# A change to a kernel

A Trainium2 kernel in raw Bass. Each change is traced through the code before it is run; then its result is given, and at the end why.

## The reference

~~~python
import numpy as np
import jax
import jax.numpy as jnp
def _softmax(x, axis=-1):
    return jax.nn.softmax(x, axis=axis)
def _gelu(x):
    return jax.nn.gelu(x, approximate=True)
def _silu(x):
    return jax.nn.silu(x)
def _sigmoid(x):
    return jax.nn.sigmoid(x)
def _layernorm(x, axis=-1, eps=1e-05):
    m = jnp.mean(x, axis=axis, keepdims=True)
    v = jnp.var(x, axis=axis, keepdims=True)
    return (x - m) / jnp.sqrt(v + eps)
def _scatter_add(tgt, idx, src, axis=0):
    return tgt.at[idx].add(src)
def _segment_sum(src, seg, n):
    return jax.ops.segment_sum(src, seg, n)
kernel_name = 'mk_adj_resnorm_d1_adj_r2_2c1de7'
def setup_inputs(seed: int=0):
    np.random.seed(seed)
    _w = jnp.asarray
    def _rec_inputs():
        import jax
        import jax.numpy as jnp
        _gk = jax.random.key(seed)
        x = -0.000929 + 1 * jax.random.normal(jax.random.fold_in(_gk, 1), (8192, 128), jnp.float32)
        _a = jax.random.bernoulli(jax.random.fold_in(_gk, 2), 0.000244141, (8192, 8192))
        _a = jnp.logical_or(_a, jnp.eye(8192, dtype=bool))
        _af = _a.astype(jnp.float32)
        _af = _af * jax.random.uniform(jax.random.fold_in(_gk, 3), (8192, 8192), jnp.float32, 0.05, 1)
        adj = _af
        return (x, adj)
    x, adj = _rec_inputs()
    def _L0_gnn_setup():
        import jax, jax.numpy as jnp
        import numpy as np
        N = 4096
        F_IN = 128
        F_OUT = 128
        key = jax.random.key(seed)
        k1, k2, k3, k4 = jax.random.split(key, 4)
        x = jax.random.normal(k1, (N, F_IN), dtype=jnp.float32)
        adjacency = jax.random.uniform(k2, (N, N), dtype=jnp.float32)
        W = jax.random.normal(k3, (F_OUT, F_IN), dtype=jnp.float32) * (1.0 / np.sqrt(F_IN))
        b = jax.random.normal(k4, (F_OUT,), dtype=jnp.float32) * 0.01
        return {'x': x, 'adjacency': adjacency, 'W': W, 'b': b}
    _L0_gnn_all = _L0_gnn_setup()
    _L0_gnn_in = {k: v for k, v in _L0_gnn_all.items() if k in ('W', 'b')}
    del _L0_gnn_all
    return {'x': x, 'adj': adj, 'L0_gnn_W': _L0_gnn_in['W'], 'L0_gnn_b': _L0_gnn_in['b']}
def reference(x, adj, L0_gnn_W, L0_gnn_b):
    import jax
    import jax.numpy as jnp
    def _L0_gnn_ref(x, adjacency, W, b):
        import jax, jax.numpy as jnp
        import numpy as np
        N = 4096
        F_IN = 128
        F_OUT = 128
        a_hat = adjacency + jnp.eye(adjacency.shape[0], dtype=adjacency.dtype)
        dinv = jnp.sum(a_hat, axis=1) ** (-0.5)
        a_norm = dinv[:, None] * a_hat * dinv[None, :]
        support = x @ W.T + b
        return a_norm @ support
    x = _layernorm(x + _L0_gnn_ref(x, adj, L0_gnn_W, L0_gnn_b), axis=-1)
    return x
_drawn_inputs = setup_inputs
def setup_inputs(seed=0):
    import zlib
    import numpy as np
    out = dict(_drawn_inputs(seed))
    spreads = {}
    factors = {'L0_gnn_b': 6.437}
    for name, (base, spread) in spreads.items():
        noise = np.random.default_rng([zlib.crc32(name.encode()), seed]).standard_normal(out[name].shape)
        drawn = base * np.exp(spread * noise) if base else spread * noise
        out[name] = jnp.asarray(drawn.astype(out[name].dtype))
    for name, factor in factors.items():
        out[name] = (out[name] * factor).astype(out[name].dtype)
    return out
~~~

## The kernel

This version passes the check below.

~~~python
from contextlib import ExitStack
import concourse.bass as bass
from concourse import mybir
F32 = mybir.dt.float32
F32R = mybir.dt.float32r
BF16 = mybir.dt.bfloat16
ALU = mybir.AluOpType
ACT = mybir.ActivationFunctionType
AX_X = mybir.AxisListType.X
P = 128
T = 4
CH = T * P
U = 4
RING = U
RRING = U
FIN = 4
V = 1
EPS = 1e-5
def runs(first, end):
    trips = max(end - first, 0) // U
    looped = trips if trips > 1 else 0
    return ([(first, looped)] if looped else []) + [(k, 0) for k in range(first + looped * U, end)]
def each(eng, spans, body):
    for base, trips in spans:
        if trips:
            with eng.Fori(0, trips) as q:
                for i in range(base, base + U):
                    body(i, q)
        else:
            body(base, 0)
def resnorm_gnn(nc, x, adj, W, b, out):
    N, F = x.shape
    G = N // CH
    assert F == P and tuple(adj.shape) == (N, N) and N % CH == 0 and G > 2 * U
    LAST = G - 1
    def unit_row(g):
        return g * g
    def unit_d(g):
        return g * g + g
    def unit_c(g):
        return g * g + g + 1
    def l_before(g):
        return g * (g - 1) // 2
    def summed_before(g):
        return g * (g + 1) // 2
    def r_count(g):
        return G - 1 - g
    def r_before(g):
        return sum(r_count(h) for h in range(g))
    x_g = x.rearrange("(g t p) f -> g p t f", p=P, t=T)
    out_g = out.rearrange("(g t p) f -> g p t f", p=P, t=T)
    def group(ap, g):
        return ap[g] if isinstance(g, int) else ap[bass.ds(g, 1)].rearrange("a p t f -> (a p) t f")
    def chunk(g, c):
        return adj[bass.ds(g * CH, CH), bass.ds(c * CH, CH)].rearrange("(t p) c -> p t c", p=P)
    with ExitStack() as ctx:
        def sb(name, shape, dtype=F32):
            return ctx.enter_context(nc.sbuf_tensor(name, shape, dtype))
        def sem(name):
            return ctx.enter_context(nc.semaphore(name))
        def bank(name, n):
            return ctx.enter_context(nc.psum_tensor(name, [P, n, CH], F32))
        ring = sb("ring", [P, RING, T, CH])
        r_ring = sb("r_ring", [P, RRING, T, CH])
        support = sb("support", [P, G, T, F])
        y_acc = sb("y_acc", [P, G, CH])
        a_hi = sb("a_hi", [P, T, CH], F32R)
        a_lo = sb("a_lo", [P, T, CH], F32R)
        l_hi = sb("l_hi", [P, 2, T, F], F32R)
        l_lo = sb("l_lo", [P, 2, T, F], F32R)
        d_hi = sb("d_hi", [P, 2, T, F], F32R)
        d_lo = sb("d_lo", [P, 2, T, F], F32R)
        unused = sb("unused", [P, T - V, CH], BF16)
        part = sb("part", [P, 2, T, G])
        row_sum = sb("row_sum", [P, 2, T])
        deg = sb("deg", [P, G, T])
        dinv = sb("dinv", [P, G, T])
        neg_half = sb("neg_half", [P, T])
        ident = sb("ident", [P, P])
        w_rows = sb("w_rows", [P, F])
        w_t = sb("w_t", [P, F])
        ones = sb("ones", [1, P])
        bias = sb("bias", [1, F])
        x_rows = sb("x_rows", [P, 2, T, F])
        x_t = sb("x_t", [P, 2, CH])
        y_last = sb("y_last", [P, 2, CH])
        x_res = sb("x_res", [P, FIN, T, F])
        z = sb("z", [P, FIN, T, F])
        stats = sb("stats", [P, 2, T, 6])
        halves = sb("halves", [P, FIN, 3, T])
        diff_sq = sb("diff_sq", [P, T])
        diff_var = sb("diff_var", [P, T])
        half_var = sb("half_var", [P, T])
        var_eps = sb("var_eps", [P, T])
        neg_mean = sb("neg_mean", [P, T])
        rstd = sb("rstd", [P, FIN, T])
        shift = sb("shift", [P, FIN, T])
        y_out = sb("y_out", [P, 2, T, F])
        ps_t = bank("ps_t", T)
        ps_row = bank("ps_row", 1)
        ps_col = bank("ps_col", 2)
        ps_fin = bank("ps_fin", 1)
        const_in = sem("const_in")
        x_in = [sem(f"x_in{k}") for k in range(2)]
        ring_in = [sem(f"ring_in{k}") for k in range(RING)]
        r_in = [sem(f"r_in{k}") for k in range(RRING)]
        res_in = [sem(f"res_in{k}") for k in range(FIN)]
        stored = [sem(f"stored{k}") for k in range(2)]
        zeroed = sem("zeroed")
        const_set = sem("const_set")
        wt_done = sem("wt_done")
        wt_copied = sem("wt_copied")
        xt_done = sem("xt_done")
        xt_copied = sem("xt_copied")
        sup_done = sem("sup_done")
        sup_copied = sem("sup_copied")
        trans_done = sem("trans_done")
        hi_done = sem("hi_done")
        lo_done = sem("lo_done")
        mm_done = sem("mm_done")
        ld_sum_v = sem("ld_sum_v")
        ld_sum_a = sem("ld_sum_a")
        r_sum_v = sem("r_sum_v")
        r_sum_a = sem("r_sum_a")
        row_summed = sem("row_summed")
        deg_ready = sem("deg_ready")
        dinv_ready = sem("dinv_ready")
        ds_ready = sem("ds_ready")
        d_hi_ready = sem("d_hi_ready")
        d_lo_ready = sem("d_lo_ready")
        l_hi_ready = sem("l_hi_ready")
        l_lo_ready = sem("l_lo_ready")
        row_saved = sem("row_saved")
        col_added = sem("col_added")
        y_turned = sem("y_turned")
        y_read = sem("y_read")
        pool_step = sem("pool_step")
        z_scaled = sem("z_scaled")
        z_ready = sem("z_ready")
        stats_step = sem("stats_step")
        stats_ready = sem("stats_ready")
        scale_ready = sem("scale_ready")
        normed = sem("normed")
        block = ctx.enter_context(nc.Block())
        def ring_at(s0, i):
            return (s0 + i) % RING
        def ring_landed(eng, s0, i, q):
            eng.wait_ge(ring_in[ring_at(s0, i)], (q + ((s0 + i) // RING + 1)) * 16)
        def r_landed(eng, n0, i, q):
            eng.wait_ge(r_in[(n0 + i) % RRING], (q + ((n0 + i) // RRING + 1)) * 16)
        @block.sync
        def _(sp):
            def load_ring(g, c, s0, i, q, summed):
                if not isinstance(summed, int) or summed > 0:
                    sp.wait_ge(ld_sum_v, summed)
                    sp.wait_ge(ld_sum_a, summed)
                if s0 + i >= RING:
                    sp.wait_ge(trans_done, (q * U + (s0 + i - RING + 1)) * T)
                slot = ring_at(s0, i)
                sp.dma_start(ring[:, slot], chunk(g, c)).then_inc(ring_in[slot], 16)
            def load_ld(g):
                def body(i, q):
                    n = summed_before(g) + (i - RING + 1 if i >= RING else 0)
                    need = q * U + n if i >= RING else n
                    load_ring(g, q * U + i, unit_row(g), i, q, need)
                return body
            def load_c(g):
                def body(i, q):
                    load_ring(q * U + i, g, unit_c(g), i, q, summed_before(g) + min(max(g + 2 + i - RING, 0), g + 1))
                return body
            def load_r(g):
                def body(i, q):
                    n0 = r_before(g)
                    if n0 + i >= RRING:
                        sp.wait_ge(r_sum_v, q * U + (n0 + i - RRING + 1))
                        sp.wait_ge(r_sum_a, q * U + (n0 + i - RRING + 1))
                    slot = (n0 + i) % RRING
                    sp.dma_start(r_ring[:, slot], chunk(g, q * U + (i + g + 1))).then_inc(r_in[slot], 16)
                return body
            sp.dma_start(w_rows[:], W).then_inc(const_in, 16)
            sp.dma_start(bias[:], b.rearrange("(a f) -> a f", a=1)).then_inc(const_in, 16)
            load_ld(0)(0, 0)
            each(sp, [(k, 0) for k in range(RRING)] + runs(RRING, r_count(0)), load_r(0))
            for g in range(G):
                if g > 0:
                    each(sp, [(k, 0) for k in range(1, min(g, RING))] + runs(RING, g), load_ld(g))
                    load_ld(g)(g, 0)
                both = min(g, r_count(g + 1)) if g < LAST else 0
                peeled = min(g, RING)
                each(sp, [(k, 0) for k in range(min(both, RING))] + runs(RING, both),
                     lambda i, q: (load_c(g)(i, q), load_r(g + 1)(i, q)))
                each(sp, [(k, 0) for k in range(both, peeled)] + runs(max(both, peeled), g), load_c(g))
                if g < LAST:
                    load_ld(g + 1)(0, 0)
                    each(sp, runs(both, r_count(g + 1)), load_r(g + 1))
        @block.gpsimd
        def _(pool):
            nc.gpsimd.memset(ident[:], 0.0).then_inc(zeroed, 1)
            nc.gpsimd.memset(ones[:], 1.0).then_inc(const_set, 1)
            nc.gpsimd.memset(neg_half[:], -0.5).then_inc(const_set, 1)
            pool.wait_ge(zeroed, 1)
            nc.gpsimd.affine_select(out=ident[:], in_=ident[:], compare_op=ALU.not_equal, fill=1.0, base=0,
                                    pattern=[[-1, P]], channel_multiplier=1).then_inc(const_set, 1)
            pool.wait_ge(const_set, 3)
            for g in range(G):
                def stage_lo(i, q):
                    slot = (l_before(g) + i) % 2
                    pool.wait_ge(l_hi_ready, q * U + (l_before(g) + i + 1))
                    nc.gpsimd.tensor_tensor(l_lo[:, slot],
                                            support[:, bass.ds(q * U + i, 1)].rearrange("p a t f -> p (a t) f"),
                                            l_hi[:, slot].bitcast(F32), ALU.subtract).then_inc(l_lo_ready, 1)
                each(pool, runs(0, g), stage_lo)
                pool.wait_ge(deg_ready, g + 1)
                nc.gpsimd.tensor_tensor(dinv[:, g], deg[:, g], neg_half[:], ALU.pow).then_inc(dinv_ready, 1)
                pool.wait_ge(dinv_ready, g + 1)
                if g == 0:
                    pool.wait_ge(sup_copied, G)
                nc.gpsimd.tensor_tensor(support[:, g], support[:, g],
                                        dinv[:, g].unsqueeze(2).to_broadcast([P, T, F]), ALU.mult)\
                  .then_inc(ds_ready, 1)
            def add_x(e):
                row, slot = (e - 1) % G, e % FIN
                pool.wait_ge(y_read, e + 1)
                nc.gpsimd.tensor_tensor(z[:, slot], z[:, slot], dinv[:, row].unsqueeze(2).to_broadcast([P, T, F]),
                                        ALU.mult).then_inc(z_scaled, 1)
                pool.wait_ge(z_scaled, e + 1)
                pool.wait_ge(res_in[slot], (e // FIN + 1) * 16)
                nc.gpsimd.tensor_tensor(z[:, slot], z[:, slot], x_res[:, slot], ALU.add).then_inc(z_ready, 1)
            def scale(e):
                slot = e % FIN
                pool.wait_ge(stats_ready, e + 1)
                if e >= FIN:
                    pool.wait_ge(normed, e - FIN + 1)
                if e >= 1:
                    pool.wait_ge(scale_ready, e)
                nc.gpsimd.tensor_scalar(neg_mean[:], halves[:, slot, 0], -0.5, None, ALU.mult).then_inc(pool_step, 1)
                nc.gpsimd.tensor_scalar(half_var[:], halves[:, slot, 2], 1.0 / F, EPS, ALU.mult, ALU.add)\
                  .then_inc(pool_step, 1)
                nc.gpsimd.tensor_tensor(diff_sq[:], halves[:, slot, 1], halves[:, slot, 1], ALU.mult)\
                  .then_inc(pool_step, 1)
                pool.wait_ge(pool_step, 6 * e + 3)
                nc.gpsimd.tensor_scalar(diff_var[:], diff_sq[:], 0.25, None, ALU.mult).then_inc(pool_step, 1)
                pool.wait_ge(pool_step, 6 * e + 4)
                nc.gpsimd.tensor_tensor(var_eps[:], diff_var[:], half_var[:], ALU.add).then_inc(pool_step, 1)
                pool.wait_ge(pool_step, 6 * e + 5)
                nc.gpsimd.tensor_tensor(rstd[:, slot], var_eps[:], neg_half[:], ALU.pow).then_inc(pool_step, 1)
                pool.wait_ge(pool_step, 6 * e + 6)
                nc.gpsimd.tensor_tensor(shift[:, slot], neg_mean[:], rstd[:, slot], ALU.mult).then_inc(scale_ready, 1)
            for e in range(G):
                add_x(e)
                if e >= 1:
                    scale(e - 1)
            scale(G - 1)
        @block.scalar
        def _(act):
            def load_x(i, q, slot):
                act.dma_start(x_rows[:, slot], group(x_g, q * U + i)).then_inc(x_in[slot], 16)
            load_x(0, 0, 0)
            load_x(1, 0, 1)
            act.wait_ge(wt_done, 1)
            nc.scalar.copy(w_t[:], ps_fin[:, 0, 0:F]).then_inc(wt_copied, 1)
            def copy_support(i, q, more):
                slot = i % 2
                act.wait_ge(xt_done, q * U + i + 1)
                if i >= 2:
                    act.wait_ge(sup_done, q * U + (i - 1))
                nc.scalar.copy(x_t[:, slot], ps_t[:, slot]).then_inc(xt_copied, 1)
                if more:
                    load_x(i + 2, q, slot)
                act.wait_ge(sup_done, q * U + i + 1)
                nc.scalar.copy(support[:, bass.ds(q * U + i, 1)].rearrange("p a t f -> p (a t f)"),
                               ps_t[:, 2 + slot]).then_inc(sup_copied, 1)
            each(act, [(0, 0), (1, 0)] + runs(2, G - 2), lambda i, q: copy_support(i, q, True))
            copy_support(G - 2, 0, False)
            copy_support(G - 1, 0, False)
            def part_at(g, c, t):
                return part[:, g % 2, t, bass.ds(c, 1)]
            def sum_share(chunk_in, g, c, summed, before, q):
                if not isinstance(before, int) or before > 0:
                    act.wait_ge(summed, before)
                for t in range(V, T):
                    done = nc.scalar.activation(unused[:, t - V], chunk_in[:, t], ACT.Copy,
                                                accum_out=part_at(g, c, t))
                done.then_inc(summed, 1)
            def sum_ld(g, i, q):
                ring_landed(act, unit_row(g), i, q)
                other = r_before(g + 1)
                if other:
                    act.wait_ge(r_sum_a, other)
                sum_share(ring[:, ring_at(unit_row(g), i)], g, q * U + i, ld_sum_a, q * U + (summed_before(g) + i), q)
            def sum_r(g):
                def body(i, q):
                    n0 = r_before(g)
                    r_landed(act, n0, i, q)
                    if g > 0:
                        act.wait_ge(ld_sum_a, summed_before(g))
                    sum_share(r_ring[:, (n0 + i) % RRING], g, q * U + (i + g + 1), r_sum_a, q * U + (n0 + i), q)
                return body
            def stage_hi(g, i, q):
                if i + l_before(g) >= 2:
                    last = (unit_row(g) + i - 1) if i >= 2 else unit_d(g - 1)
                    act.wait_ge(mm_done, (q * U + last) * T)
                if i == 0:
                    act.wait_ge(ds_ready, g)
                nc.scalar.copy(l_hi[:, (l_before(g) + i) % 2],
                               support[:, bass.ds(q * U + i, 1)].rearrange("p a t f -> p (a t) f"))\
                  .then_inc(l_hi_ready, 1)
            def evac(s0, i, q, j):
                act.wait_ge(trans_done, (q * U + (s0 + i)) * T + (j + 1))
                if s0 + i >= 1:
                    act.wait_ge(mm_done, (q * U + (s0 + i - 1)) * T + (j + 1))
                nc.scalar.copy(a_hi[:, j], ps_t[:, j]).then_inc(hi_done, 1)
            def unit(s0, i, q, more=True, between=None):
                evac(s0, i, q, 2)
                evac(s0, i, q, 3)
                if between:
                    between()
                if more:
                    evac(s0, i + 1, q, 0)
                    evac(s0, i + 1, q, 1)
            def unit_l(g):
                def body(i, q):
                    sum_ld(g, i + 1, q)
                    unit(unit_row(g), i, q, True, lambda: stage_hi(g, i + 1, q))
                return body
            def split_ds(g):
                act.wait_ge(ds_ready, g + 1)
                if g >= 2:
                    act.wait_ge(mm_done, unit_row(g - 1) * T)
                nc.scalar.copy(d_hi[:, g % 2], support[:, g]).then_inc(d_hi_ready, 1)
            each(act, runs(0, r_count(0)), sum_r(0))
            evac(0, 0, 0, 0)
            evac(0, 0, 0, 1)
            for g in range(G):
                if g == 0:
                    sum_ld(0, 0, 0)
                else:
                    sum_ld(g, 0, 0)
                    stage_hi(g, 0, 0)
                    each(act, runs(0, g - 1), unit_l(g))
                    sum_ld(g, g, 0)
                    unit(unit_row(g), g - 1, 0)
                split_ds(g)
                unit(unit_d(g), 0, 0)
                act.wait_ge(mm_done, (unit_d(g) + 1) * T)
                nc.scalar.copy(y_acc[:, g] if g < LAST else y_last[:, 0], ps_row[:, 0]).then_inc(row_saved, 1)
                if g < LAST:
                    both = min(g, r_count(g + 1))
                    each(act, runs(0, both), lambda i, q: (unit(unit_c(g), i, q), sum_r(g + 1)(i, q)))
                    each(act, runs(both, g), lambda i, q: unit(unit_c(g), i, q))
                    each(act, runs(both, r_count(g + 1)), sum_r(g + 1))
            def fin_row(i, q):
                return LAST if (isinstance(q, int) and i == 0) else q * U + (i - 1)
            def load_res(i, q):
                slot = i % FIN
                act.dma_start(x_res[:, slot], group(x_g, fin_row(i, q))).then_inc(res_in[slot], 16)
            def norm(i, q, more):
                slot = i % FIN
                act.wait_ge(scale_ready, q * U + i + 1)
                if i >= 2:
                    act.wait_ge(stored[i % 2], (q * (U // 2) + (i - 2) // 2 + 1) * 16)
                for t in range(T):
                    done = nc.scalar.activation(y_out[:, i % 2, t], z[:, slot, t], ACT.Identity,
                                                bias=shift[:, slot, t:t + 1], scale=rstd[:, slot, t:t + 1])
                done.then_inc(normed, 1)
                if more:
                    load_res(i + FIN, q)
                act.wait_ge(normed, q * U + i + 1)
                act.dma_start(group(out_g, fin_row(i, q)), y_out[:, i % 2]).then_inc(stored[i % 2], 16)
            for e in range(FIN):
                load_res(e, 0)
            s0 = unit_c(LAST)
            LAG = 3
            for k in range(LAG + 2):
                unit(s0, k, 0)
                if k >= LAG:
                    norm(k - LAG, 0, True)
            each(act, runs(LAG + 2, LAST - 1),
                 lambda i, q: (unit(s0, i, q), norm(i - LAG, q, True)))
            unit(s0, LAST - 1, 0, False)
            for e in range(LAST - 1 - LAG, G):
                norm(e, 0, e + FIN < G)
            act.wait_ge(stored[0], G // 2 * 16)
            act.wait_ge(stored[1], G // 2 * 16)
        @block.vector
        def _(dve):
            def sum_ld(g, i, q):
                ring_landed(dve, unit_row(g), i, q)
                nc.vector.tensor_reduce(part[:, g % 2, 0:V, bass.ds(q * U + i, 1)].rearrange("p t a -> p (t a)"),
                                        ring[:, ring_at(unit_row(g), i), 0:V], AX_X, ALU.add).then_inc(ld_sum_v, 1)
            def sum_r(g):
                def body(i, q):
                    n0 = r_before(g)
                    r_landed(dve, n0, i, q)
                    nc.vector.tensor_reduce(
                        part[:, g % 2, 0:V, bass.ds(q * U + (i + g + 1), 1)].rearrange("p t a -> p (t a)"),
                        r_ring[:, (n0 + i) % RRING, 0:V], AX_X, ALU.add).then_inc(r_sum_v, 1)
                return body
            def lo(s0, i, q, j):
                dve.wait_ge(hi_done, (q * U + (s0 + i)) * T + (j + 1))
                nc.vector.tensor_tensor(a_lo[:, j], ps_t[:, j], a_hi[:, j].bitcast(F32), ALU.subtract)\
                  .then_inc(lo_done, 1)
            def unit(s0, i, q, more=True, between=None):
                lo(s0, i, q, 2)
                lo(s0, i, q, 3)
                if between:
                    between()
                if more:
                    lo(s0, i + 1, q, 0)
                    lo(s0, i + 1, q, 1)
            def unit_l(g):
                def body(i, q):
                    sum_ld(g, i + 1, q)
                    unit(unit_row(g), i, q)
                return body
            def total(g):
                dve.wait_ge(ld_sum_v, summed_before(g + 1))
                dve.wait_ge(ld_sum_a, summed_before(g + 1))
                dve.wait_ge(r_sum_v, r_before(g + 1))
                dve.wait_ge(r_sum_a, r_before(g + 1))
                nc.vector.tensor_reduce(row_sum[:, g % 2], part[:, g % 2], AX_X, ALU.add).then_inc(row_summed, 1)
                dve.wait_ge(row_summed, g + 1)
                nc.vector.tensor_scalar(deg[:, g], row_sum[:, g % 2], 1.0, None, ALU.add).then_inc(deg_ready, 1)
            def split_ds(g):
                dve.wait_ge(d_hi_ready, g + 1)
                nc.vector.tensor_tensor(d_lo[:, g % 2], support[:, g], d_hi[:, g % 2].bitcast(F32), ALU.subtract)\
                  .then_inc(d_lo_ready, 1)
            def add_c(g):
                def body(i, q):
                    n = l_before(g) + i
                    dve.wait_ge(mm_done, (q * U + (unit_c(g) + i + 1)) * T)
                    rows = y_acc[:, bass.ds(q * U + i, 1)].rearrange("p a c -> p (a c)")
                    to = rows if g < LAST else y_last[:, (i + 1) % 2]
                    nc.vector.tensor_tensor(to, rows, ps_col[:, n % 2], ALU.add).then_inc(col_added, 1)
                return body
            each(dve, runs(0, r_count(0)), sum_r(0))
            lo(0, 0, 0, 0)
            lo(0, 0, 0, 1)
            for g in range(G):
                sum_ld(g, 0, 0)
                if g == 0:
                    total(g)
                else:
                    each(dve, runs(0, g - 1), unit_l(g))
                    sum_ld(g, g, 0)
                    unit(unit_row(g), g - 1, 0, True, lambda: total(g))
                split_ds(g)
                unit(unit_d(g), 0, 0)
                if g > 0:
                    dve.wait_ge(row_saved, g)
                    dve.wait_ge(col_added, l_before(g))
                if g < LAST:
                    both = min(g, r_count(g + 1))
                    each(dve, runs(0, both),
                         lambda i, q: (unit(unit_c(g), i, q), add_c(g)(i, q), sum_r(g + 1)(i, q)))
                    each(dve, runs(both, g), lambda i, q: (unit(unit_c(g), i, q), add_c(g)(i, q)))
                    each(dve, runs(both, r_count(g + 1)), sum_r(g + 1))
            def read_y(i, q):
                slot = i % FIN
                row = LAST if (isinstance(q, int) and i == 0) else q * U + (i - 1)
                e = q * U + i
                if i >= FIN:
                    dve.wait_ge(normed, e - (FIN - 1))
                dve.wait_ge(y_turned, e + 1)
                ds = support[:, bass.ds(row, 1)].rearrange("p a t f -> p (a t) f")
                turned = ps_fin[:, 0].rearrange("p (t f) -> p t f", f=F)
                nc.vector.tensor_tensor(z[:, slot], turned, ds, ALU.add).then_inc(y_read, 1)
            def halve(i, q):
                slot = i % FIN
                e = q * U + i
                dve.wait_ge(z_ready, e + 1)
                for t in range(T):
                    done = nc.vector.bn_stats(stats[:, i % 2, t], z[:, slot, t])
                done.then_inc(stats_step, 1)
                dve.wait_ge(stats_step, e + 1)
                mean_e, mean_o = stats[:, i % 2, :, 1], stats[:, i % 2, :, 4]
                nc.vector.tensor_tensor(halves[:, slot, 0], mean_e, mean_o, ALU.add)
                nc.vector.tensor_tensor(halves[:, slot, 1], mean_e, mean_o, ALU.subtract)
                nc.vector.tensor_tensor(halves[:, slot, 2], stats[:, i % 2, :, 2], stats[:, i % 2, :, 5], ALU.add)\
                  .then_inc(stats_ready, 1)
            def last(i, q, more=True):
                if i >= 2:
                    dve.wait_ge(y_turned, q * U + i)
                unit(unit_c(LAST), i, q, more)
                add_c(LAST)(i, q)
                if i >= 1:
                    halve(i - 1, q)
                read_y(i, q)
            each(dve, [(k, 0) for k in range(5)] + runs(5, LAST - 1), last)
            last(LAST - 1, 0, False)
            halve(LAST - 1, 0)
            read_y(LAST, 0)
            halve(LAST, 0)
        @block.tensor
        def _(pe):
            pe.wait_ge(const_in, 32)
            pe.wait_ge(const_set, 3)
            nc.tensor.transpose(ps_fin[:, 0, 0:F], w_rows[:], ident[:]).then_inc(wt_done, 1)
            def turn_x(i, q):
                slot = i % 2
                pe.wait_ge(x_in[slot], (q * (U // 2) + (i // 2 + 1)) * 16)
                if i >= 2:
                    pe.wait_ge(xt_copied, q * U + (i - 1))
                for t in range(T):
                    done = nc.tensor.transpose(ps_t[:, slot, t * P:(t + 1) * P], x_rows[:, slot, t], ident[:])
                done.then_inc(xt_done, 1)
            def mul_x(i, q):
                slot = i % 2
                pe.wait_ge(xt_copied, q * U + i + 1)
                if i >= 2:
                    pe.wait_ge(sup_copied, q * U + (i - 1))
                for t in range(T):
                    to = ps_t[:, 2 + slot, t * F:(t + 1) * F]
                    nc.tensor.matmul(to, x_t[:, slot, t * P:(t + 1) * P], w_t[:], start=True, stop=False)
                    done = nc.tensor.matmul(to, ones[:], bias[:], start=False, stop=True)
                done.then_inc(sup_done, 1)
            turn_x(0, 0)
            pe.wait_ge(wt_copied, 1)
            each(pe, [(0, 0)] + [(k, 0) for k in range(1, 3)] + runs(3, G - 1),
                 lambda i, q: (turn_x(i + 1, q), mul_x(i, q)))
            mul_x(G - 1, 0)
            pe.wait_ge(sup_copied, G)
            def turn(s0, i, q, j):
                if j == 0:
                    ring_landed(pe, s0, i, q)
                slot = ring_at(s0, i)
                for t in range(T):
                    done = nc.tensor.transpose(ps_t[:, j, t * P:(t + 1) * P],
                                               ring[:, slot, t, j * P:(j + 1) * P], ident[:])
                done.then_inc(trans_done, 1)
            def mul(s0, i, q, j, w_hi, w_lo, to, start, stop):
                pe.wait_ge(lo_done, (q * U + (s0 + i)) * T + (j + 1))
                nc.tensor.matmul(to, w_hi[:, j], a_hi[:, j], start=start, stop=False)
                nc.tensor.matmul(to, w_hi[:, j], a_lo[:, j], start=False, stop=False)
                nc.tensor.matmul(to, w_lo[:, j], a_hi[:, j], start=False, stop=stop).then_inc(mm_done, 1)
            def unit(s0, i, q, w_hi, w_lo, to, opens, closes, more=True):
                turn(s0, i, q, 2)
                mul(s0, i, q, 0, w_hi, w_lo, to, opens, False)
                turn(s0, i, q, 3)
                mul(s0, i, q, 1, w_hi, w_lo, to, False, False)
                if more:
                    turn(s0, i + 1, q, 0)
                mul(s0, i, q, 2, w_hi, w_lo, to, False, False)
                if more:
                    turn(s0, i + 1, q, 1)
                mul(s0, i, q, 3, w_hi, w_lo, to, False, closes)
            def unit_of_l(g):
                def body(i, q):
                    n = l_before(g) + i
                    pe.wait_ge(l_lo_ready, q * U + (n + 1))
                    if i == 0:
                        pe.wait_ge(row_saved, g)
                    unit(unit_row(g), i, q, l_hi[:, n % 2], l_lo[:, n % 2], ps_row[:, 0], i == 0, False)
                return body
            def unit_of_c(g, more=True):
                def body(i, q):
                    n = l_before(g) + i
                    if n >= 2:
                        pe.wait_ge(col_added, q * U + (n - 1))
                    unit(unit_c(g), i, q, d_hi[:, g % 2], d_lo[:, g % 2], ps_col[:, n % 2], True, True, more)
                return body
            turn(0, 0, 0, 0)
            turn(0, 0, 0, 1)
            for g in range(G):
                if g > 0:
                    each(pe, [(0, 0)] + runs(1, g), unit_of_l(g))
                pe.wait_ge(d_lo_ready, g + 1)
                unit(unit_d(g), 0, 0, d_hi[:, g % 2], d_lo[:, g % 2], ps_row[:, 0], g == 0, True)
                if g < LAST:
                    each(pe, runs(0, g), unit_of_c(g))
            def turn_back(i, q):
                e = q * U + i
                if i == 0:
                    pe.wait_ge(row_saved, G)
                else:
                    pe.wait_ge(col_added, e + l_before(LAST))
                    pe.wait_ge(y_read, e)
                for t in range(T):
                    done = nc.tensor.transpose(ps_fin[:, 0, t * P:(t + 1) * P],
                                               y_last[:, i % 2, t * P:(t + 1) * P], ident[:])
                done.then_inc(y_turned, 1)
            each(pe, [(0, 0)] + runs(1, LAST - 1), lambda i, q: (unit_of_c(LAST)(i, q), turn_back(i, q)))
            unit_of_c(LAST, False)(LAST - 1, 0)
            turn_back(LAST - 1, 0)
            turn_back(LAST, 0)
_INS = ['x', 'adj', 'L0_gnn_W', 'L0_gnn_b']
def kernel(**inputs):
    import numpy as _np
    import concourse.bacc as _bacc
    from concourse import mybir as _mybir
    from concourse.bass_utils import run_bass_kernel_spmd as _run
    nc = _bacc.Bacc("TRN2", target_bir_lowering=False, num_devices=1)
    arrays, args = {}, []
    for name in _INS:
        a = _np.ascontiguousarray(inputs[name])
        arrays[f"in_{name}_dram"] = a
        args.append(nc.dram_tensor(f"in_{name}_dram", a.shape, _mybir.dt.from_np(a.dtype), kind="ExternalInput").ap())
    x = arrays["in_x_dram"]
    args.append(nc.dram_tensor("out_0_dram", x.shape, _mybir.dt.from_np(x.dtype), kind="ExternalOutput").ap())
    resnorm_gnn(nc, *args)
    r = _run(nc, [arrays], core_ids=[0])
    return r.results[0]["out_0_dram"]
~~~

## The check

Each version is built for the chip and then run in the instruction-level simulator with its race detector on. The run must end, and the outputs must be finite and agree with the reference within bounds. A version can fail by a data race, a semaphore race, a deadlock, NaN or inf, wrong values, a read of memory that it has not written, or a refusal by the build. The simulator fills memory that was never written with NaN and refuses most reads of bytes that still belong to an earlier tile. The race detector takes semaphore waits and drains, with what follows from them, as order. Queue order serves between TensorE's matmuls and transposes, except in the row-tile case below; on another engine it does not order a compute instruction's write after an earlier compute instruction's read, whatever the distance. It also counts as data races, when nothing orders them, two engines on one PSUM bank and 32-partition quadrant, reads included; two matmuls from different row tiles of one tiling mode into one bank and quadrant; and two Pool instructions in which different Q7 cores both read or both write the same 16 partitions, the cores being counted from each operand's start partition. A wait on an engine's compute instruction covers its earlier compute instructions. Most reads of SBUF or PSUM bytes last written under another tensor's name are refused, padding included.

## Change 1, to the kernel above

~~~diff
--- before.py
+++ after.py
@@ -47,6 +47,8 @@
         return G - 1 - g
     def r_before(g):
         return sum(r_count(h) for h in range(g))
+    def r_shared_before(g):
+        return max(r_before(g) - r_count(0), 0)
     x_g = x.rearrange("(g t p) f -> g p t f", p=P, t=T)
     out_g = out.rearrange("(g t p) f -> g p t f", p=P, t=T)
     def group(ap, g):
@@ -81,10 +83,9 @@
         w_t = sb("w_t", [P, F])
         ones = sb("ones", [1, P])
         bias = sb("bias", [1, F])
-        x_rows = sb("x_rows", [P, 2, T, F])
+        x_rows = sb("x_rows", [P, FIN, T, F])
         x_t = sb("x_t", [P, 2, CH])
         y_last = sb("y_last", [P, 2, CH])
-        x_res = sb("x_res", [P, FIN, T, F])
         z = sb("z", [P, FIN, T, F])
         stats = sb("stats", [P, 2, T, 6])
         halves = sb("halves", [P, FIN, 3, T])
@@ -101,10 +102,9 @@
         ps_col = bank("ps_col", 2)
         ps_fin = bank("ps_fin", 1)
         const_in = sem("const_in")
-        x_in = [sem(f"x_in{k}") for k in range(2)]
+        x_in = [sem(f"x_in{k}") for k in range(FIN)]
         ring_in = [sem(f"ring_in{k}") for k in range(RING)]
         r_in = [sem(f"r_in{k}") for k in range(RRING)]
-        res_in = [sem(f"res_in{k}") for k in range(FIN)]
         stored = [sem(f"stored{k}") for k in range(2)]
         zeroed = sem("zeroed")
         const_set = sem("const_set")
@@ -120,6 +120,7 @@
         mm_done = sem("mm_done")
         ld_sum_v = sem("ld_sum_v")
         ld_sum_a = sem("ld_sum_a")
+        r0_sum = sem("r0_sum")
         r_sum_v = sem("r_sum_v")
         r_sum_a = sem("r_sum_a")
         row_summed = sem("row_summed")
@@ -172,8 +173,12 @@
                 def body(i, q):
                     n0 = r_before(g)
                     if n0 + i >= RRING:
-                        sp.wait_ge(r_sum_v, q * U + (n0 + i - RRING + 1))
-                        sp.wait_ge(r_sum_a, q * U + (n0 + i - RRING + 1))
+                        shared = r_shared_before(g) + i - RRING + 1
+                        if g == 0 or shared <= 0:
+                            sp.wait_ge(r0_sum, q * U + (n0 + i - RRING + 1))
+                        else:
+                            sp.wait_ge(r_sum_v, q * U + shared)
+                            sp.wait_ge(r_sum_a, q * U + shared)
                     slot = (n0 + i) % RRING
                     sp.dma_start(r_ring[:, slot], chunk(g, q * U + (i + g + 1))).then_inc(r_in[slot], 16)
                 return body
@@ -192,7 +197,8 @@
                 each(sp, [(k, 0) for k in range(both, peeled)] + runs(max(both, peeled), g), load_c(g))
                 if g < LAST:
                     load_ld(g + 1)(0, 0)
-                    each(sp, runs(both, r_count(g + 1)), load_r(g + 1))
+                    first = RRING if g == 0 else 0
+                    each(sp, [(k, 0) for k in range(first)] + runs(max(both, first), r_count(g + 1)), load_r(g + 1))
         @block.gpsimd
         def _(pool):
             nc.gpsimd.memset(ident[:], 0.0).then_inc(zeroed, 1)
@@ -224,8 +230,8 @@
                 nc.gpsimd.tensor_tensor(z[:, slot], z[:, slot], dinv[:, row].unsqueeze(2).to_broadcast([P, T, F]),
                                         ALU.mult).then_inc(z_scaled, 1)
                 pool.wait_ge(z_scaled, e + 1)
-                pool.wait_ge(res_in[slot], (e // FIN + 1) * 16)
-                nc.gpsimd.tensor_tensor(z[:, slot], z[:, slot], x_res[:, slot], ALU.add).then_inc(z_ready, 1)
+                pool.wait_ge(x_in[slot], ((G + e) // FIN + 1) * 16)
+                nc.gpsimd.tensor_tensor(z[:, slot], z[:, slot], x_rows[:, slot], ALU.add).then_inc(z_ready, 1)
             def scale(e):
                 slot = e % FIN
                 pool.wait_ge(stats_ready, e + 1)
@@ -253,49 +259,52 @@
             scale(G - 1)
         @block.scalar
         def _(act):
-            def load_x(i, q, slot):
-                act.dma_start(x_rows[:, slot], group(x_g, q * U + i)).then_inc(x_in[slot], 16)
-            load_x(0, 0, 0)
-            load_x(1, 0, 1)
+            def load_x(k, slot):
+                act.dma_start(x_rows[:, slot], group(x_g, k)).then_inc(x_in[slot], 16)
+            for k in range(FIN):
+                load_x(k, k)
             act.wait_ge(wt_done, 1)
             nc.scalar.copy(w_t[:], ps_fin[:, 0, 0:F]).then_inc(wt_copied, 1)
-            def copy_support(i, q, more):
-                slot = i % 2
+            def copy_x(i, q, more):
                 act.wait_ge(xt_done, q * U + i + 1)
                 if i >= 2:
                     act.wait_ge(sup_done, q * U + (i - 1))
-                nc.scalar.copy(x_t[:, slot], ps_t[:, slot]).then_inc(xt_copied, 1)
+                nc.scalar.copy(x_t[:, i % 2], ps_t[:, i % 2]).then_inc(xt_copied, 1)
                 if more:
-                    load_x(i + 2, q, slot)
+                    load_x(q * U + (i + FIN), i % FIN)
+            def copy_support(i, q):
                 act.wait_ge(sup_done, q * U + i + 1)
                 nc.scalar.copy(support[:, bass.ds(q * U + i, 1)].rearrange("p a t f -> p (a t f)"),
-                               ps_t[:, 2 + slot]).then_inc(sup_copied, 1)
-            each(act, [(0, 0), (1, 0)] + runs(2, G - 2), lambda i, q: copy_support(i, q, True))
-            copy_support(G - 2, 0, False)
-            copy_support(G - 1, 0, False)
+                               ps_t[:, 2 + i % 2]).then_inc(sup_copied, 1)
+            copy_x(0, 0, True)
+            each(act, [(0, 0)] + runs(1, G - FIN - 1), lambda i, q: (copy_x(i + 1, q, True), copy_support(i, q)))
+            for k in range(G - FIN - 1, G - 1):
+                copy_x(k + 1, 0, False)
+                copy_support(k, 0)
+            copy_support(G - 1, 0)
             def part_at(g, c, t):
                 return part[:, g % 2, t, bass.ds(c, 1)]
-            def sum_share(chunk_in, g, c, summed, before, q):
-                if not isinstance(before, int) or before > 0:
-                    act.wait_ge(summed, before)
-                for t in range(V, T):
+            def sum_share(chunk_in, g, c, summed, before, landed):
+                def step(t):
+                    if t == V:
+                        if not isinstance(before, int) or before > 0:
+                            act.wait_ge(summed, before)
+                        landed()
                     done = nc.scalar.activation(unused[:, t - V], chunk_in[:, t], ACT.Copy,
                                                 accum_out=part_at(g, c, t))
-                done.then_inc(summed, 1)
+                    if t == T - 1:
+                        done.then_inc(summed, 1)
+                return [lambda t=t: step(t) for t in range(V, T)]
             def sum_ld(g, i, q):
-                ring_landed(act, unit_row(g), i, q)
-                other = r_before(g + 1)
-                if other:
-                    act.wait_ge(r_sum_a, other)
-                sum_share(ring[:, ring_at(unit_row(g), i)], g, q * U + i, ld_sum_a, q * U + (summed_before(g) + i), q)
-            def sum_r(g):
-                def body(i, q):
-                    n0 = r_before(g)
-                    r_landed(act, n0, i, q)
-                    if g > 0:
-                        act.wait_ge(ld_sum_a, summed_before(g))
-                    sum_share(r_ring[:, (n0 + i) % RRING], g, q * U + (i + g + 1), r_sum_a, q * U + (n0 + i), q)
-                return body
+                if r_shared_before(g + 1):
+                    act.wait_ge(r_sum_a, r_shared_before(g + 1))
+                return sum_share(ring[:, ring_at(unit_row(g), i)], g, q * U + i, ld_sum_a,
+                                 q * U + (summed_before(g) + i), lambda: ring_landed(act, unit_row(g), i, q))
+            def sum_r(g, i, q):
+                n0 = r_before(g)
+                act.wait_ge(ld_sum_a, summed_before(g))
+                return sum_share(r_ring[:, (n0 + i) % RRING], g, q * U + (i + g + 1), r_sum_a,
+                                 q * U + (r_shared_before(g) + i), lambda: r_landed(act, n0, i, q))
             def stage_hi(g, i, q):
                 if i + l_before(g) >= 2:
                     last = (unit_row(g) + i - 1) if i >= 2 else unit_d(g - 1)
@@ -310,50 +319,48 @@
                 if s0 + i >= 1:
                     act.wait_ge(mm_done, (q * U + (s0 + i - 1)) * T + (j + 1))
                 nc.scalar.copy(a_hi[:, j], ps_t[:, j]).then_inc(hi_done, 1)
-            def unit(s0, i, q, more=True, between=None):
-                evac(s0, i, q, 2)
-                evac(s0, i, q, 3)
-                if between:
-                    between()
-                if more:
-                    evac(s0, i + 1, q, 0)
-                    evac(s0, i + 1, q, 1)
+            def unit(s0, i, q, more=True, steps=()):
+                steps = list(steps)
+                for n, j in enumerate((2, 3, 0, 1)):
+                    if n < 2 or more:
+                        evac(s0, i + n // 2, q, j)
+                    if n < len(steps):
+                        steps[n]()
+                for step in steps[T:]:
+                    step()
             def unit_l(g):
                 def body(i, q):
-                    sum_ld(g, i + 1, q)
-                    unit(unit_row(g), i, q, True, lambda: stage_hi(g, i + 1, q))
+                    sums = sum_ld(g, i + 1, q)
+                    unit(unit_row(g), i, q, True, [*sums[:-1], lambda: stage_hi(g, i + 1, q), sums[-1]])
                 return body
             def split_ds(g):
                 act.wait_ge(ds_ready, g + 1)
                 if g >= 2:
                     act.wait_ge(mm_done, unit_row(g - 1) * T)
                 nc.scalar.copy(d_hi[:, g % 2], support[:, g]).then_inc(d_hi_ready, 1)
-            each(act, runs(0, r_count(0)), sum_r(0))
             evac(0, 0, 0, 0)
             evac(0, 0, 0, 1)
             for g in range(G):
-                if g == 0:
-                    sum_ld(0, 0, 0)
-                else:
-                    sum_ld(g, 0, 0)
+                for step in sum_ld(g, 0, 0):
+                    step()
+                if g > 0:
                     stage_hi(g, 0, 0)
                     each(act, runs(0, g - 1), unit_l(g))
-                    sum_ld(g, g, 0)
-                    unit(unit_row(g), g - 1, 0)
+                    unit(unit_row(g), g - 1, 0, True, sum_ld(g, g, 0))
                 split_ds(g)
                 unit(unit_d(g), 0, 0)
                 act.wait_ge(mm_done, (unit_d(g) + 1) * T)
                 nc.scalar.copy(y_acc[:, g] if g < LAST else y_last[:, 0], ps_row[:, 0]).then_inc(row_saved, 1)
                 if g < LAST:
                     both = min(g, r_count(g + 1))
-                    each(act, runs(0, both), lambda i, q: (unit(unit_c(g), i, q), sum_r(g + 1)(i, q)))
+                    each(act, runs(0, both), lambda i, q: unit(unit_c(g), i, q, True, sum_r(g + 1, i, q)))
                     each(act, runs(both, g), lambda i, q: unit(unit_c(g), i, q))
-                    each(act, runs(both, r_count(g + 1)), sum_r(g + 1))
+                    each(act, runs(both, r_count(g + 1)), lambda i, q: [step() for step in sum_r(g + 1, i, q)])
             def fin_row(i, q):
                 return LAST if (isinstance(q, int) and i == 0) else q * U + (i - 1)
             def load_res(i, q):
                 slot = i % FIN
-                act.dma_start(x_res[:, slot], group(x_g, fin_row(i, q))).then_inc(res_in[slot], 16)
+                act.dma_start(x_rows[:, slot], group(x_g, fin_row(i, q))).then_inc(x_in[slot], 16)
             def norm(i, q, more):
                 slot = i % FIN
                 act.wait_ge(scale_ready, q * U + i + 1)
@@ -392,32 +399,37 @@
                 def body(i, q):
                     n0 = r_before(g)
                     r_landed(dve, n0, i, q)
+                    share = V if g else T
                     nc.vector.tensor_reduce(
-                        part[:, g % 2, 0:V, bass.ds(q * U + (i + g + 1), 1)].rearrange("p t a -> p (t a)"),
-                        r_ring[:, (n0 + i) % RRING, 0:V], AX_X, ALU.add).then_inc(r_sum_v, 1)
+                        part[:, g % 2, 0:share, bass.ds(q * U + (i + g + 1), 1)].rearrange("p t a -> p (t a)"),
+                        r_ring[:, (n0 + i) % RRING, 0:share], AX_X, ALU.add).then_inc(r_sum_v if g else r0_sum, 1)
                 return body
             def lo(s0, i, q, j):
                 dve.wait_ge(hi_done, (q * U + (s0 + i)) * T + (j + 1))
                 nc.vector.tensor_tensor(a_lo[:, j], ps_t[:, j], a_hi[:, j].bitcast(F32), ALU.subtract)\
                   .then_inc(lo_done, 1)
-            def unit(s0, i, q, more=True, between=None):
+            def unit(s0, i, q, more=True, after_2=None, after_3=None):
                 lo(s0, i, q, 2)
+                if after_2:
+                    after_2()
                 lo(s0, i, q, 3)
-                if between:
-                    between()
+                if after_3:
+                    after_3()
                 if more:
                     lo(s0, i + 1, q, 0)
                     lo(s0, i + 1, q, 1)
             def unit_l(g):
                 def body(i, q):
-                    sum_ld(g, i + 1, q)
-                    unit(unit_row(g), i, q)
+                    unit(unit_row(g), i, q, True, lambda: sum_ld(g, i + 1, q))
                 return body
             def total(g):
                 dve.wait_ge(ld_sum_v, summed_before(g + 1))
                 dve.wait_ge(ld_sum_a, summed_before(g + 1))
-                dve.wait_ge(r_sum_v, r_before(g + 1))
-                dve.wait_ge(r_sum_a, r_before(g + 1))
+                if g == 0:
+                    dve.wait_ge(r0_sum, r_count(0))
+                else:
+                    dve.wait_ge(r_sum_v, r_shared_before(g + 1))
+                    dve.wait_ge(r_sum_a, r_shared_before(g + 1))
                 nc.vector.tensor_reduce(row_sum[:, g % 2], part[:, g % 2], AX_X, ALU.add).then_inc(row_summed, 1)
                 dve.wait_ge(row_summed, g + 1)
                 nc.vector.tensor_scalar(deg[:, g], row_sum[:, g % 2], 1.0, None, ALU.add).then_inc(deg_ready, 1)
@@ -442,8 +454,7 @@
                     total(g)
                 else:
                     each(dve, runs(0, g - 1), unit_l(g))
-                    sum_ld(g, g, 0)
-                    unit(unit_row(g), g - 1, 0, True, lambda: total(g))
+                    unit(unit_row(g), g - 1, 0, True, lambda: sum_ld(g, g, 0), lambda: total(g))
                 split_ds(g)
                 unit(unit_d(g), 0, 0)
                 if g > 0:
@@ -452,7 +463,7 @@
                 if g < LAST:
                     both = min(g, r_count(g + 1))
                     each(dve, runs(0, both),
-                         lambda i, q: (unit(unit_c(g), i, q), add_c(g)(i, q), sum_r(g + 1)(i, q)))
+                         lambda i, q: (unit(unit_c(g), i, q, True, lambda: sum_r(g + 1)(i, q)), add_c(g)(i, q)))
                     each(dve, runs(both, g), lambda i, q: (unit(unit_c(g), i, q), add_c(g)(i, q)))
                     each(dve, runs(both, r_count(g + 1)), sum_r(g + 1))
             def read_y(i, q):
@@ -498,11 +509,11 @@
             nc.tensor.transpose(ps_fin[:, 0, 0:F], w_rows[:], ident[:]).then_inc(wt_done, 1)
             def turn_x(i, q):
                 slot = i % 2
-                pe.wait_ge(x_in[slot], (q * (U // 2) + (i // 2 + 1)) * 16)
+                pe.wait_ge(x_in[i % FIN], (q + (i // FIN + 1)) * 16)
                 if i >= 2:
                     pe.wait_ge(xt_copied, q * U + (i - 1))
                 for t in range(T):
-                    done = nc.tensor.transpose(ps_t[:, slot, t * P:(t + 1) * P], x_rows[:, slot, t], ident[:])
+                    done = nc.tensor.transpose(ps_t[:, slot, t * P:(t + 1) * P], x_rows[:, i % FIN, t], ident[:])
                 done.then_inc(xt_done, 1)
             def mul_x(i, q):
                 slot = i % 2
~~~

### Trace

1. Hunks in order.
 - `r_shared_before(g)` is new: 0 for g ≤ 1, then `r_before(g) - 15`.
 - `x_rows` goes from 2 to 4 slots. `x_res` and `res_in` go, and `x_in` has 4 semaphores.
 - `r0_sum` is new. `load_r` picks `r0_sum` or `r_sum_v`/`r_sum_a`, and SP peels four `load_r(1)` trips.
 - Pool's `add_x` reads `x_rows` and waits on `x_in`.
 - ACT: `load_x`, `copy_x`/`copy_support` are skewed. Sums become lists of steps threaded through `unit`, and ACT drops round 0 of the r sums.
 - DVE: `sum_r(0)` takes all T rows. Sums move after `lo(...2)`, and `total` waits on new counts.
 - PE: `turn_x` uses 4 slots.

2. Constants: N=8192, so G=16, LAST=15. `r_count(0)`=15, `r_before(1)`=15, `r_before(2)`=29. SBUF shrinks by two 8 KiB slots per partition, so no space question arises.

3. x loading. ACT issues groups 0..3. `copy_x(i+1)` with i=0, then `runs(1, 11)`: two trips over i=1..4 (i=1..8), then 9 and 10. The last `more` call is `copy_x(11)`, which loads group 15 into slot 3. `copy_x(0)` loads 4 and `copy_x(1)` loads 5, so none is skipped. Each load follows `act.wait_ge(xt_done, i+1)` for the group that used the slot. PE waits `(q + i//4 + 1)*16`: group 4 waits for 32 on `x_in[0]`, group 15 for 64 on `x_in[3]`. Each matches the load count.

4. Can the skew deadlock or collide in PSUM? PE runs turn 0, turn 1, mul 0, turn 2, mul 1. ACT runs copy_x 0, copy_x 1, support 0, copy_x 2. `turn_x(2)` needs `xt_copied` 1 and `copy_x(2)` needs `sup_done` 1: both are earlier. `mul_x(15)` needs `sup_copied` 14, given by `copy_support(13)`, before `copy_x(15)`. Banks 0/1 are rewritten after `xt_copied`, banks 2/3 after `sup_copied`, and `x_t` after `sup_done`. Closed.

5. Residual loads. `load_res(0..3)` overwrite `x_rows`, last read by PE for groups 12..15, and ACT passed `xt_done` 16 in `copy_x(15)`. Pool waits `((16+e)//4+1)*16`: 80 for e=0, 96 for e=4. Each slot had four loads (64), so the fifth gives 80. `load_res(4)` follows `scale_ready` 1, which Pool sends after `add_x(0)` through `z_ready` and `stats_ready`. No PE wait can be met by these increments, since PE's waits ended before `xt_done` 16.

6. r_ring in round 0. `load_r(0)` waits `r0_sum >= q*4 + i - 3`. DVE alone reads these chunks, all of `0:T`, and increments once per chunk. ACT no longer reads them, so no reader is uncovered.

7. r_ring in round 1. n0=15. i=0..3 gives shared = -3..0 and waits on `r0_sum` 12..15, the chunks n-4. The peel is needed because the branch is static; afterwards `runs(4, 14)` starts at i=4 with shared=1, waiting on `r_sum_v` and `r_sum_a` 1. Later trip q=1, i=4 waits for 5, chunk 8 needing shared chunk 4. Correct. Round 2: `r_shared_before`=14, i=0 waits for 11, still positive, so the branch is right inside loops as well.

8. Operand of the wide reduction: output `part[:, 0, 0:4, ds(c,1)]` rearranged to `p (t a)`, t with step 16 and a of size 1. Can a size-1 dim merge when its step does not chain? `group` already merges `(a p)` with a's step 65536 against p spanning 128*128, so a size-1 dim merges there. The input is [P,4,512], the output [P,4]. Legal for VectorE in SBUF.

9. `part` coverage. Round 0: DVE writes t 0..3, columns 1..15; DVE t 0 and ACT t 1..3 write column 0. `total(0)` waits for `r0_sum` 15, `ld_sum_v` 1 and `ld_sum_a` 1. Round 1: columns 2..15 are shared sums, 14 in number = `r_shared_before(2)`. For round 15 the count is 120-15=105. Reuse of part[0] at `sum_r(2)`: ACT is past `split_ds(1)`, hence `ds_ready` 2, hence `total`; DVE waited on `row_summed`.

10. `unused` on ACT is rewritten by each sum. `sum_ld` waits for `r_sum_a` at all previous shared sums, and step V waits for the previous `ld_sum_a`. `sum_r` waits `ld_sum_a >= summed_before(g)` and step V waits for `r_sum_a` before. For `sum_r(1,0)`, `ld_sum_a` 1 covers `sum_ld(0,0)`. The increment is on t=3, and its wait covers t=1 and 2. The evac copies in between touch `a_hi` only.

11. Does `total(g)` block the step that feeds it? DVE: lo 2, `sum_ld`, lo 3, `total`, then lo next 0. ACT: evac 2, s0, evac 3, s1, evac next 0, s2 with the increment. Evac next 0 needs PE's turn of next 0 and `mm_done` of the current j=0. PE runs turn 2, mul 0, turn 3, mul 1, turn next 0; muls 0 and 1 need lo 0 and lo 1, already done. So s2 is reached without DVE passing `total`. PE's later mul 2 and mul 3 use lo 2 and lo 3. No cycle.

12. `stage_hi(i+1)` now follows evac next 0. That turn precedes PE's wait on `l_lo_ready` of unit i+1, and `stage_hi` waits for `mm_done` only up to unit i-1. No cycle.

13. SP against the delayed sums. In C rounds SP issues c(i), r(i), c(i+1). r(i) waits for the sum of r(i-4), finished in unit i-4; c(i+1) waits for transposes of four units earlier. ACT in unit i needs r(i) and c(i+1): both are issuable. At round 0, `load_ld(1)(0)` needs `ld_sum` 1, sent before the round 1 shared sums, and the remaining r loads are consumed by ACT and DVE before unit 1. `load_ld(1)(1)` comes after them, and PE needs it later still.

14. Ring semaphores: `ring_in` waits on ACT moved later, but reuse of each L/D slot still waits for `ld_sum_a` and `ld_sum_v`, so no later increment can meet an old wait. On `r_in`, ACT has no round 0 wait and round 1's i=0 waits for 64 on slot 3, its fourth load (n=3,7,11,15).

15. No fault stands. The riskiest new access is the residual load into `x_rows`, closed by `xt_done` 16 and `scale_ready`; the riskiest order is `total` against the late s2, closed by PE's turn of next 0 preceding mul 2. The forecast is a pass, with small doubt on the strided `(t a)` merge.

Verdict before the run: it passes the check (chance of passing: 88 in 100).

### Result

The version passed the check.

## Why change 1 passed

A near version deadlocked:

~~~text
DeadlockException: Deadlock detected!
simulate(): machine quiescent with 17 timeline(s) still parked — deadlock:
  core 0 I-12739: parked on SemWait { wait: SyncWait { sync_type: semaphore, id: 139, ant_name: Some("l_lo_ready"), wait_mode: sem_ge_imm, wait_value: Some(1), wait_reg: None }, receive_overhead_ns: 12 }
  core 0 I-19578: parked on SemWait { wait: SyncWait { sync_type: semaphore, id: 129, ant_name: Some("r0_sum"), wait_mode: sem_ge_reg, wait_value: None, wait_reg: Some("SP_tmp_124") }, receive_overhead_ns: 0 }
[cut]
~~~

From that version to this one:

~~~diff
--- before.py
+++ after.py
@@ -198,5 +198,6 @@
                 if g < LAST:
                     load_ld(g + 1)(0, 0)
-                    each(sp, runs(both, r_count(g + 1)), load_r(g + 1))
+                    first = RRING if g == 0 else 0
+                    each(sp, [(k, 0) for k in range(first)] + runs(max(both, first), r_count(g + 1)), load_r(g + 1))
         @block.gpsimd
         def _(pool):
~~~

The fragile place is `load_r(1)`. Its choice between `r0_sum` and the shared counts is made while the program is built, from the static `i`. For g=1, n0 is 15 and `shared` is i-3, so i=0..3 wait on `r0_sum` for 12..15. Only those four trips may do so, because DVE increments `r0_sum` once for each of the `r_count(0)` = 15 chunks.

At g=0 `both` is 0. The near version's `runs(both, r_count(g + 1))` is `runs(0, 14)`: three looped trips over i=0..3, then 12 and 13. In the second trip q*U is 4, so i=0 waits for `r0_sum` 16, which never comes. The message shows that `r0_sum` wait with `sem_ge_reg` and register `SP_tmp_124`, a looped wait on SP. ACT likely then starves in `sum_r(1)` before `stage_hi(1, 0, 0)`, so PE, the only engine that waits on `l_lo_ready`, stays parked at 1 in `unit_of_l(1)`; the message names no engine for that wait.

Here `first = RRING if g == 0 else 0` peels i=0..3 with q=0, and `runs(4, 14)` loops over i=4..7, where `shared` is positive and `q * U + shared` counts correctly. Round 2 starts at a wait for 11, so it needs no peel. The rule comes from the code: a looped wait's branch and semaphore must hold for every trip.

On a chip. No chip run of this version is shown, and a pass in the simulator leaves that open.

The trace in hindsight. The forecast was right. Step 7 decided it: it found the static branch, the peel, the waits 12..15 and the first shared wait of 1, which is exactly the place where the near version hung. Step 2 is false in "two 8 KiB slots per partition": one `x_rows` slot is T*F = 512 floats, 2 KiB, so the saving is 4 KiB in all. SBUF still shrinks, so its conclusion stands. The pass settles the doubt left in steps 8 and 15 about the `(t a)` merge: the build took it and the values agreed.

To carry over. When a wait inside a helper picks its semaphore from a static loop index, run the second trip by hand and compare the awaited value with that semaphore's total number of increments; trips across the switch must be peeled.
